# A change to a kernel

A Trainium2 kernel in raw Bass. Each change is traced through the code before it is run; then its result is given, and at the end why.

## The inputs

The reference program's inputs, by name, type and shape:

~~~text
x: float32 [8, 128, 256]
fside_S2_0: float32 [128]
ctx_2048: float32 [8, 128, 256]
L0_attn_W_q: float32 [256, 256]
L0_attn_W_kv: float32 [256, 256]
L0_attn_W_o: float32 [256, 256]
L0_xattn_k: float32 [16, 256]
L0_ffn_W1: float32 [8, 256, 512]
L0_ffn_b1: float32 [8, 512]
L0_ffn_W2: float32 [8, 512, 512]
L0_ffn_b2: float32 [8, 512]
L0_ffn_W3: float32 [8, 512, 256]
L0_ffn_b3: float32 [8, 256]
L0_ffn_Wg: float32 [256, 8]
L0_ffn_bg: float32 [8]
L1_attn_Wqa: float32 [256, 192]
L1_attn_Wqb: float32 [192, 2048]
L1_attn_Wkva: float32 [256, 128]
L1_attn_Wkvb: float32 [64, 3072]
L1_attn_Wo: float32 [2048, 256]
L1_xattn_wq: float32 [256, 256]
L1_xattn_bq: float32 [256]
L1_xattn_wkv: float32 [512, 256]
L1_xattn_bkv: float32 [512]
L1_xattn_wp: float32 [256, 256]
L1_xattn_bp: float32 [256]
L1_ffn_w_gate: float32 [1024, 256]
L1_ffn_w_up: float32 [1024, 256]
L1_ffn_w_down: float32 [256, 1024]
~~~

## The kernel

This version passes the check below. Parts that the changes do not touch are left out, as marked.

~~~python
from contextlib import ExitStack
import numpy as np
import concourse.bass as bass
from concourse import mybir
P = 128
NT = 8
D = 256
DC = D // P
NE = 8
FH = 512
FC = FH // P
CH = 8
HG = P // CH
SCALED_BY_VECTOR = 5
POOL_HALVES = 4
QUARTERS = 4
H4 = 16
QL = 192
S4 = float(np.float32(P) ** np.float32(-0.5))
SLOTS = 2 * P
# ... lines 21 to 26 stand in the diff
F32 = mybir.dt.float32
F16 = mybir.dt.float16
BF16 = mybir.dt.bfloat16
I32 = mybir.dt.int32
U32 = mybir.dt.uint32
EARLY = ("fourier", "inverse", "group8")
def shape_constants():
    n = np.arange(16)
    parts = {}
    parts["ident"] = np.eye(P)
    parts["upper"] = np.triu(np.ones((P, P)))
    parts["group8"] = np.kron(np.eye(HG), np.ones((CH, CH)))
    parts["ones"] = np.ones((P, P))
    f = np.zeros((D, 2, 16, 8))
    c = np.zeros((3, 16, 8, D))
    for h in range(16):
# ... lines 43 to 56 left out
    parts["cos"] = np.repeat(np.cos(ang), 2, axis=1)
    parts["sin"] = np.stack([-np.sin(ang), np.sin(ang)], axis=2).reshape(P, 64)
# ... lines 59 to 61 left out
    parts["spot"] = np.repeat((np.arange(P)[:, None] % 32 == np.arange(4)[None, :]).astype(np.float32), P, axis=1)
    parts["iota"] = np.tile(np.arange(16.0), (P, 1))
    parts["before"] = np.tile(np.tril(np.ones((NE, NE))).reshape(1, -1), (P, 1))
# ... lines 65 to 71 left out
def decoder_kernel(nc, a, out):
    with ExitStack() as ctx:
        named = {}
        def sem(name):
            if name not in named:
                named[name] = ctx.enter_context(nc.semaphore(name))
            return named[name]
        def sb(name, shape, dt=F32, scope=ctx):
            return scope.enter_context(nc.sbuf_tensor(name, shape, dt))
        bank = [ctx.enter_context(nc.psum_tensor(f"bank{k}", [P, 512], F32)) for k in range(8)]
        ncol = max(hi for _, hi in CONST_AT.values())
        nlate = min(CONST_AT[name][0] for name in EARLY)
        const = sb("const", [P, nlate])
        cst = {name: const[:, lo:hi] for name, (lo, hi) in CONST_AT.items() if name not in EARLY}
        x = sb("x", [P, NT, D])
        s2c = ExitStack()
        cx = sb("cx", [P, NT, D], F32, s2c)
        s2c.close()
        wo4a = sb("wo4a", [P, H4 // 2, D])
        wvo = wo4a
        sc = ExitStack()
        cxT = sb("cxT", [P, DC, NT, P], F32, sc)
        sc.close()
        sc = ExitStack()
        wab = sb("wab", [P, 3, 8, 64], F32, sc)
        sb("wab_rest", [P, 512], F32, sc)
        sc.close()
        sb("context_place", [P, DC, NT, P])
# ... lines 100 to 108 stand in the diff
        xsc = sb("xsc", [P, 3, NT])
        fws = sb("fws", [P, 4, 3])
        fsg = sb("fsg", [P, NT, 2])
        fsn = sb("fsn", [P, 2, 2])
        fsd = sb("fsd", [P, 2, 4])
        be = sb("be", [P, 2, 2, FC])
        bT = sb("bT", [P, 2 * NE * FC], F32)
        b3 = sb("b3", [NE, D], F32)
        wg = sb("wg", [P, DC, NE], F32)
        bg = sb("bg", [P, NE], F32)
        lg = sb("lg", [P, NT, NE], F32)
        gm = sb("gm", [P, NT], F32)
        gs = sb("gs", [P, 2, NT], F32)
        gw = sb("gw", [P, NT, NE], F32)
        top = sb("top", [P, NT, 8], F32)
        topi = sb("topi", [P, NT, 8], U32)
# ... lines 125 to 132 left out
        pos = sb("pos", [P, 2, NT], U32)
        eidg = sb("eidg", [P, 16, NE - 1], F32)
        eidf = sb("eidf", [P, 16], F32)
        eid = sb("eid", [P, 16], I32)
        comb = sb("comb", [P, NT, NE], F32)
        sx = ExitStack()
        xn = sb("xn", [P, NT, D], F32, sx)
# ... lines 140 to 158 left out
        cst.update({name: const12[:, lo - nlate:hi - nlate] for name, (lo, hi) in CONST_AT.items() if name in EARLY})
# ... lines 160 to 225 left out
        yg = sb("yg", [P, NT, 2, D], F32, sy)
# ... lines 227 to 242 left out
        q5T, q5r = xnT, xn
# ... lines 244 to 270 left out
        ys = nc.dram_tensor("expert_rows", (ET * SLOTS, D), F32, kind="Internal").ap()
# ... lines 272 to 291 left out
        def _(sp):
# ... lines 293 to 338 left out
            def rows_in(i, u):
                sp.dma_start(xg[:, u], xs[bass.ds(i * (2 * SLOTS) + SLOTS * u, SLOTS), :].rearrange("(b p) d -> p b d", p=P)).then_inc(sem(f"xg{u}_loaded"), 16)
            def rows_out(i, u):
                sp.wait_ge(sem("y_ready"), i * 2 + (u + 3))
                sp.dma_start(ys[bass.ds(i * (2 * SLOTS) + SLOTS * u, SLOTS), :].rearrange("(b p) d -> p b d", p=P), yb[:, u]).then_inc(sem(f"y{u}_stored"), 16)
            sp.wait_ge(sem("scattered"), 16 * 2 * NT)
            for j in range(2):
                rows_in(0, j)
            sp.wait_ge(sem("prep4_psum"), 8)
            sp.dma_start(wqa[:], a["L1_attn_Wqa"].rearrange("(c p) n -> p c n", p=P)).then_inc(sem("w4_loaded"), 16)
            sp.dma_start(wkva[:], a["L1_attn_Wkva"].rearrange("(c p) n -> p c n", p=P)).then_inc(sem("w4_loaded"), 16)
            sp.wait_ge(sem("w_split_dve"), 6)
            sp.dma_start(wqb[:, :, 1].rearrange("p c h n -> p c (h n)"), a["wqb_rope"].rearrange("p (c n) -> p c n", c=3)).then_inc(sem("w4_loaded"), 16)
            with sp.Fori(0, ET // 2 - 1) as i:
                for u in range(2):
                    sp.wait_ge(sem("xgT_psum"), i * 2 + (u + 1))
                    rows_in(i + 1, u)
                    rows_out(i, u)
            last = ET // 2 - 1
            sp.wait_ge(sem("xgT_psum"), ET - 2)
            rows_in(last + 1, 0)
            rows_out(last, 0)
# ... lines 361 to 367 stand in the diff
            with nc.allow_non_contiguous_dma(reason="one value per partition"):
                sp.dma_start(bq5[:], a["L1_xattn_bq"].rearrange("(c p) -> p c", p=P)).then_inc(sem("w5_loaded"), 16)
            sp.dma_start(bp5[:], a["L1_xattn_bp"].partition_broadcast(P)).then_inc(sem("w5_loaded"), 16)
            sp.dma_start(bv5[:], a["L1_xattn_bkv"][D:2 * D].partition_broadcast(P)).then_inc(sem("w5_loaded"), 16)
            with nc.allow_non_contiguous_dma(reason="one value per partition"):
                sp.dma_start(bk5[:], a["L1_xattn_bkv"][0:D].rearrange("(c p) -> p c", p=P)).then_inc(sem("w5_loaded"), 16)
            sp.wait_ge(sem("wab_moved"), 1)
            sp.dma_start(cxT[:].rearrange("p c t s -> p (c t s)"), a["ctxT"]).then_inc(sem("cxT_loaded"), 16)
            x_done(sp, 4, NT - 1)
            for i, (name, c) in enumerate((("L1_ffn_w_gate", 8), ("L1_ffn_w_up", 8), ("L1_ffn_w_down", 2))):
                sp.dma_start(fw[:, i, :].rearrange("p (c n) -> p c n", c=c), a[name].rearrange("(c p) n -> p c n", p=P)).then_inc(sem("w6_loaded"), 16)
            with sp.Fori(0, NT) as t:
                sp.wait_ge(sem("x6_added"), t + 3)
                sp.dma_start(out[bass.ds(t, 1)].rearrange("b s d -> s (b d)"), x[:, bass.ds(t, 1), :].rearrange("p t d -> p (t d)")).then_inc(sem("stored"), 16)
            sp.wait_ge(sem("stored"), 16 * NT)
        @block.gpsimd
        def _(pool):
# ... lines 385 to 387 left out
            def split_low(k):
# ... lines 389 to 394 left out
                for q in range(QUARTERS):
                    part = slice(cols.start + 512 * q, cols.start + 512 * q + 512)
                    last = nc.gpsimd.tensor_tensor(wsp[:, e, 1, part], wraw[:, half, 512 * q:512 * q + 512], wsp[:, e, 0, part], ALU.subtract)
# ... lines 398 to 415 left out
                for c in range(DC):
                    g = slice(CH * h, CH * h + CH)
                    nc.gpsimd.tensor_tensor(
                        kvp[:, h % 2, c, :].rearrange("p (b i j) -> p b i j", b=NT, i=CH),
                        xnT[:, c, :, g].unsqueeze(3).to_broadcast([P, NT, CH, CH]),
                        cxT[:, c, :, g].unsqueeze(2).to_broadcast([P, NT, CH, CH]),
                        ALU.mult).then_inc(sem("kvp_ready"), 1)
            for k in range(POOL_HALVES, 10):
                split_low(k)
            pool.wait_ge(sem("zero_filled"), 32)
            pool.wait_ge(sem("route_ready"), 4)
            for t in range(NT):
                for r in range(2):
                    pool.indirect_dma_start(xs[:, :], bass.IndirectOffsetOnAxis(ap=pos[:, r, t:t + 1], axis=0), xn[:, t, :], None).then_inc(sem("scattered"), 16)
            pool.wait_ge(sem("y0_stored"), 16 * (ET // 2 + 2))
# ... lines 431 to 437 stand in the diff
                cosb = cst["cos"].unsqueeze(1).to_broadcast([P, 4, 64])
                sinb = cst["sin"].rearrange("p (f two) -> p f two", two=2).unsqueeze(1).to_broadcast([P, 4, 32, 2])
                turned = rq[:, g % 2, 1].rearrange("p h (f two) -> p h f two", two=2)
                pool.wait_ge(sem("q4_copied"), i * 8 + (4 * u + g + 3))
                nc.gpsimd.tensor_tensor(rq[:, g % 2, 0], v, cosb, ALU.mult).then_inc(sem("rope_step"), 1)
                for two in range(2):
                    nc.gpsimd.tensor_tensor(turned[:, :, :, two], pairs[:, :, :, 1 - two], sinb[:, :, :, two], ALU.mult).then_inc(sem("rope_step"), 1)
                pool.wait_ge(sem("rope_step"), i * 24 + (3 * (4 * u + g) + 3))
                nc.gpsimd.tensor_tensor(v, rq[:, g % 2, 0], rq[:, g % 2, 1], ALU.add).then_inc(sem("roped"), 1)
            def divide(i, j):
                u, hs = j // 4, slice(4 * (j % 4), 4 * (j % 4) + 4)
                pool.wait_ge(sem("r4_ready"), i * 8 + (j + 1))
                nc.gpsimd.tensor_tensor(sm[:, u, hs, :], sm[:, u, hs, :],
# ... lines 451 to 464 stand in the diff
                pair4(i, i + 1 if i + 1 < NT // 2 else None)
            pool.wait_ge(sem("x4_added"), NT + 1)
            nc.gpsimd.memset(vpad[:].rearrange("p t h d -> p (t h d)"), 0.0).then_inc(sem("prep5_pool"), 1)
            nc.gpsimd.memset(n4[:].rearrange("p u n -> p (u n)"), 0.0).then_inc(sem("prep5_pool"), 1)
            pool.wait_ge(sem("prep5_pool"), 1)
            nc.gpsimd.memset(vpad[:, :, :, 16:17], 1.0).then_inc(sem("prep5_pool"), 1)
            pool.wait_ge(sem("scale5_ready"), 1)
            nc.gpsimd.tensor_tensor(sdiag[:], cst["ident"].unsqueeze(1).to_broadcast([P, NT, P]),
                                    xsc[:, 1, :].unsqueeze(2).to_broadcast([P, NT, P]), ALU.mult).then_inc(sem("prep5_pool"), 1)
            pool.wait_ge(sem("w5_loaded"), 112)
            pool.wait_ge(sem("xi_ready"), 1)
            nc.gpsimd.tensor_tensor(x[:], x[:], bp5[:].unsqueeze(1).to_broadcast([P, NT, D]), ALU.add).then_inc(sem("prep5_pool"), 1)
            pool.wait_ge(sem("prep5_pool"), 5)
            for t in range(NT):
                pool.wait_ge(sem("ot_ready"), t + 1)
                nc.gpsimd.tensor_tensor(x[:, t, :], x[:, t, :], ot[:, t % 2, :], ALU.add).then_inc(sem("x5_added"), 1)
        @block.scalar
# ... lines 482 to 495 stand in the diff
                    nc.scalar.copy(xnT[:, 0, 4 * half:4 * half + 4, :].rearrange("p t s -> p (t s)"), bank[2 * half][:]).then_inc(sem("xnT_act"), 1)
            def split_high(k):
# ... lines 498 to 504 stand in the diff
                act.wait_ge(sem("prep1_psum"), c + 2)
                nc.scalar.copy(toF[:, c, :], bank[5 + c][:]).then_inc(sem("prep1_ready"), 1)
            xnT_copies(1)
            def norms(half):
                act.wait_ge(sem("ss_done"), 4 * half + 4)
                cols = slice(P * half, P * half + P)
                nc.scalar.activation(sn[:, cols], ss[:, cols], ACT.Sqrt).then_inc(sem("norm_ready"), 1)
            for t in range(NT):
                act.wait_ge(sem("qk_psum"), t + 1)
                if t >= 2:
                    act.wait_ge(sem("ss_done"), t - 1)
                nc.scalar.activation(sq[:, t % 2, :], bank[t % 4][:], ACT.Square).then_inc(sem("sq_ready"), 1)
                nc.scalar.copy(qk[:, t, :], bank[t % 4][:]).then_inc(sem("qk_ready"), 1)
                if t == 3:
                    norms(0)
            act.wait_ge(sem("prep1_psum"), 4)
            nc.scalar.copy(toO[:, 0:2, :].rearrange("p c n -> p (c n)"), bank[7][:]).then_inc(sem("prep1_ready"), 1)
            act.wait_ge(sem("prep1_psum"), 5)
            nc.scalar.copy(toO[:, 2, :], bank[4][:, 0:D]).then_inc(sem("prep1_ready"), 1)
            nc.scalar.copy(identb[:], cst["ident"]).then_inc(sem("prep1_ready"), 1)
            norms(1)
            for t in range(NT):
                act.wait_ge(sem("kq_psum"), t + 1)
# ... lines 528 to 534 stand in the diff
            act.wait_ge(sem("zero_filled"), 32)
# ... lines 536 to 542 stand in the diff
            split_high(9)
            act.wait_ge(sem("route_ready"), 1)
            nc.scalar.activation(gw[:].rearrange("p t e -> p (t e)"), lg[:].rearrange("p t e -> p (t e)"), ACT.Exp).then_inc(sem("gate_act"), 1)
            split_high(10)
            split_high(11)
            for k in range(2):
                act.wait_ge(sem("gate_psum"), k + 4)
                nc.scalar.copy(combT[:, 4 * k:4 * k + 4, :].rearrange("p t s -> p (t s)"), bank[5 + k][0:NE, :]).then_inc(sem("gate_act"), 1)
            moves4 = list(prep4_moves())
            def prep(lo, hi):
                for k in range(lo, hi):
                    act.wait_ge(sem("prep4_psum"), k + 1)
                    nc.scalar.copy(*moves4[k]).then_inc(sem("prep4_act"), 1)
            prep(0, 2)
            split_high(12)
            prep(2, 4)
# ... lines 559 to 569 left out
            def hidden(layer, i, u):
                e = act.value_load(eid[0:1, bass.ds(i * 2 + u, 1)], min_val=0, max_val=NE - 1)
                nc.scalar.copy(be[:, layer - 1, u, :], bT[:, bass.ds(e * FC + 32 * (layer - 1), FC)]).then_inc(sem("bias_ready"), 1)
# ... lines 573 to 577 left out
                    for k in range(2):
                        last = nc.scalar.activation(hf[:, p, SLOTS * k:SLOTS * k + SLOTS], bank[2 * (layer - 1) + p][:, SLOTS * k:SLOTS * k + SLOTS],
                                                    ACT.Gelu, bias=be[:, layer - 1, u, 2 * p + k:2 * p + k + 1])
                    last.then_inc(sem(f"h{layer}_f32"), 1)
            def expert_out(i, u):
                act.wait_ge(sem("l3_psum"), i * 2 + (u + 1))
                act.wait_ge(sem(f"y{u}_stored"), i * 16 + 16)
                nc.scalar.copy(yb[:, u].rearrange("p b d -> p (b d)"), bank[4 + u][:]).then_inc(sem("y_ready"), 1)
            preload(ACT.Gelu)
            hidden(1, 0, 0)
            with act.Fori(0, ET // 2) as i:
                for u in range(2):
                    hidden(2, i, u)
                    hidden(1, i + u, 1 - u)
                    expert_out(i, u)
            hidden(2, ET // 2, 0)
# ... lines 594 to 607 stand in the diff
                nc.scalar.copy(ql0[:].rearrange("p u s -> p (u s)"), bank[0][:, 0:2 * P])
                nc.scalar.copy(ql1[:].rearrange("p u s -> p (u s)"), bank[0][:, 2 * P:4 * P]).then_inc(sem("lat_copied"), 1)
            def key_latents(i, u):
                act.wait_ge(sem("kv_psum"), i * 2 + (u + 1))
                nc.scalar.copy(kvT[:, u, :], bank[0][:, 0:P]).then_inc(sem("kvT_ready"), 1)
            def exps(i, u, g):
                act.wait_ge(sem("nm_ready"), i * 8 + (4 * u + g + 1))
                for h in range(4 * g, 4 * g + 4):
                    last = nc.scalar.activation(sm[:, u, h, :], sm[:, u, h, :], ACT.Exp, bias=nm[:, u, h:h + 1], accum_out=rsum[:, u, h:h + 1])
                last.then_inc(sem("exp_ready"), 1)
            def queries(i, j):
                u, g = j // 4, j % 4
                act.wait_ge(sem("q4_psum"), i * 8 + (j + 1))
                nc.scalar.copy(qs[:, u, 4 * g:4 * g + 4, :].rearrange("p h n -> p (h n)"), bank[1 + g % 2][:]).then_inc(sem("q4_copied"), 1)
            def pair4(i, after):
                for j in range(8):
# ... lines 624 to 629 left out
                    if after is not None:
                        if j == 0:
                            query_latents(after)
                        else:
                            queries(after, j - 1)
                    if j >= 2:
                        exps(i, (j - 2) // 4, (j - 2) % 4)
                if after is not None:
                    queries(after, 7)
                exps(i, 1, 2)
                exps(i, 1, 3)
                for u in range(2):
                    for k in range(2):
                        act.wait_ge(sem("pv_psum"), i * 4 + (2 * u + k + 1))
                        nc.scalar.copy(oT[:, u, 4 * k:4 * k + 4, :].rearrange("p h n -> p (h n)"), bank[7 if k == 0 else 0][:]).then_inc(sem("oT_ready"), 1)
                    if after is not None:
                        key_latents(after, u)
            query_latents(0)
# ... lines 648 to 658 stand in the diff
            queries(0, 5)
            xnT_pair(3)
            queries(0, 6)
# ... lines 662 to 668 stand in the diff
                act.wait_ge(sem("prep5_psum"), k + 1)
                for par in range(2):
                    nc.scalar.activation(kx2[:, c, 4 * half:4 * half + 4, par, :], bank[k][:].rearrange("p (t s) -> p t s", t=4), ACT.Identity,
                                         bias=bkm[:, c, par:par + 1], scale=cst["parity"][:, par:par + 1]).then_inc(sem("prep5_act"), 1)
            act.wait_ge(sem("prep5_psum"), 5)
            nc.scalar.copy(ewT[:].rearrange("p w c n -> p (w c n)"), bank[6][:].bitcast(BF16)).then_inc(sem("prep5_act"), 1)
            act.wait_ge(sem("prep5_psum"), 6)
            nc.scalar.copy(ewb[:], bank[7][:, 0:D]).then_inc(sem("prep5_act"), 1)
            def xiT_copy(s):
                act.wait_ge(sem("xiT_psum"), 2 * (s - 5) + 1)
                nc.scalar.copy(xiT[:, 0].rearrange("p t s -> p (t s)"), bank[4 if s == 5 else 0][:].bitcast(BF16)).then_inc(sem("xiT_ready"), 1)
            def magnitudes(k):
                act.wait_ge(sem("w6_loaded"), 48)
                nc.scalar.activation(fi[:, k, :], fw[:, k, :], ACT.Abs, accum_out=fws[:, 0, k:k + 1]).then_inc(sem("w6_magnitudes"), 1)
            def ternary_rounded(k):
                act.wait_ge(sem("w6_scale"), 1)
                nc.scalar.activation(fw[:, k, :], fw[:, k, :], ACT.Copy, bias=ROUND, scale=fws[:, 3, k:k + 1]).then_inc(sem("w6_rounded"), 1)
            for half in range(2):
                act.wait_ge(sem("prep5_psum"), half + 7)
                nc.scalar.copy(sx5[:, 4 * half:4 * half + 4, :].rearrange("p t s -> p (t s)"), bank[half][:]).then_inc(sem("prep5_act"), 1)
            xiT_copy(5)
            for k in range(4):
                half, c = k // 2, k % 2
                act.wait_ge(sem("q5r_ready"), k + 1)
                nc.scalar.activation(q5T[:, c, 4 * half:4 * half + 4, :].rearrange("p t s -> p (t s)"),
# ... lines 694 to 700 stand in the diff
            def exps5(p):
                if p >= 2:
                    act.wait_ge(sem("pv5_psum"), p - 1)
                for r in range(4):
                    act.wait_ge(sem("sT5_psum"), 4 * p + r + 1)
                    nc.scalar.activation(pT5[:, p % 2, r].rearrange("p j s -> p (j s)"), bank[4 + r][:], ACT.Exp).then_inc(sem("exp5_ready"), 1)
            def sums_out(p):
                act.wait_ge(sem("pv5_psum"), p + 1)
                nc.scalar.copy(oTs[:, p % 2, :], bank[4][:]).then_inc(sem("oTs_ready"), 1)
            def outputs5(p):
                act.wait_ge(sem("oiT_psum"), p + 1)
                nc.scalar.copy(oiT[:, p % 2].rearrange("p c s -> p (c s)"), bank[5][:, 0:P].bitcast(BF16)).then_inc(sem("oiT_ready"), 1)
            for p in range(NT):
                most_turned(p)
                exps5(p)
                sums_out(p)
                if p >= 1:
                    outputs5(p - 1)
                if p in (0, 1):
# ... lines 720 to 728 stand in the diff
                dst = fguT[:, k % 2, k // 2, :] if k < 4 else fdT[:, 4 * (k - 4):4 * (k - 4) + 4, :].rearrange("p c n -> p (c n)")
                nc.scalar.copy(dst, b16).then_inc(sem("w6T_ready"), 1)
            for k in range(6):
                ternary_copy(k)
            preload(ACT.Silu)
            act.wait_ge(sem("xn_scaled"), 1)
            for t in range(SCALED_BY_VECTOR, NT):
                nc.scalar.activation(xn[:, t, :], xn[:, t, :], ACT.Copy, bias=ROUND, scale=xsc[:, 2, t:t + 1]).then_inc(sem("xn_scaled"), 1)
            xiT_copy(6)
            def silu(i, u):
                act.wait_ge(sem("fsn_ready"), i * 2 + (u + 1))
                act.wait_ge(sem("gu_psum"), i * 4 + (2 * u + 1))
                for k in range(2):
                    nc.scalar.activation(fg[:, u, 512 * k:512 * k + 512], bank[2 * u + k][:], ACT.Silu, scale=fsn[:, u, 0:1]).then_inc(sem("silu_ready"), 1)
            def rounded(i, u):
                act.wait_ge(sem("f_step"), i * 10 + (5 * u + 5))
                nc.scalar.activation(fq[:, u, :], fh[:, u, :], ACT.Copy, bias=ROUND, scale=fsd[:, u, 2:3]).then_inc(sem("fq_ready"), 1)
# ... lines 746 to 748 left out
            silu(0, 0)
            silu(0, 1)
            rounded(0, 0)
            with act.Fori(0, NT // 2 - 1) as i:
                for u in range(2):
                    silu(i + 1, u)
                    rounded(i + u, 1 - u)
                    turned(i, u)
            rounded(NT // 2 - 1, 1)
            turned(NT // 2 - 1, 0)
            turned(NT // 2 - 1, 1)
        @block.vector
        def _(dve):
            own = [0]
            def then(ins):
# ... lines 764 to 772 stand in the diff
                then(nc.vector.tensor_tensor(r[:, 1], r[:, 0], tmp[:, 0], ALU.mult))
            def stats(s, t):
                x_done(dve, s - 1, t)
                nc.vector.bn_stats(st[:, t, :], x[:, t, :]).then_inc(sem("ln_stats"), 1)
            def layernorm(s):
# ... lines 778 to 795 stand in the diff
                    nc.vector.tensor_copy(xnT[:, 1, 4 * half:4 * half + 4, :].rearrange("p t s -> p (t s)"), bank[2 * half + 1][:]).then_inc(sem("xnT_dve"), 1)
            layernorm(1)
            xnT_copies(1)
            def square_sums(t):
                dve.wait_ge(sem("sq_ready"), t + 1)
                nc.vector.tensor_reduce(ss[:, 32 * t:32 * t + 32],
                                        sq[:, t % 2, :].rearrange("p (w a h k) -> p w h a k", w=2, a=2, k=8),
                                        AX.XY, ALU.add).then_inc(sem("ss_done"), 1)
            def inverse_norms(half):
                cols = slice(P * half, P * half + P)
                dve.wait_ge(sem("norm_ready"), half + 1)
                rsqrt_refined(ss[:, cols], sn[:, cols], rn[:, :, cols], nn[:, :, cols])
            def unit_coefficients(t):
                dve.wait_ge(sem("qk_ready"), t + 1)
                for w in range(2):
# ... lines 811 to 838 left out
            for k in range(4):
                two = slice(2 * k, 2 * k + 2)
                dve.wait_ge(sem("xn_ready"), NT + 2 * k + 2)
                nc.vector.scalar_tensor_tensor(wsk[:, two, :], xn[:, two, :], skip[:, 0:1], cx[:, two, :],
# ... lines 843 to 879 left out
            nc.vector.tensor_tensor(lg[:], lg[:], gm[:].unsqueeze(2).to_broadcast([P, NT, NE]), ALU.subtract).then_inc(sem("route_ready"), 1)
            dve.wait_ge(sem("gate_act"), 2)
            then(nc.vector.tensor_reduce(gs[:, 0, :], gw[:], AX.X, ALU.add))
            then(nc.vector.reciprocal(gs[:, 1, :], gs[:, 0, :]))
# ... lines 884 to 907 left out
            then(nc.vector.tensor_tensor(tri[:], cst["before"].rearrange("p (e f) -> p e f", e=NE), tl[:, 0, :].unsqueeze(1).to_broadcast([P, NE, NE]), ALU.mult))
            then(nc.vector.tensor_reduce(tl[:, 1, :], tri[:], AX.X, ALU.add))
            then(nc.vector.tensor_tensor(tl[:, 2, :], tl[:, 1, :], tl[:, 0, :], ALU.subtract))
# ... lines 911 to 915 left out
            nc.vector.tensor_copy(pos[:], posf[:]).then_inc(sem("route_ready"), 1)
# ... lines 917 to 920 left out
            def split_low(k):
                cols = slice(2048 * (k % 2), 2048 * (k % 2) + 2048)
                dve.wait_ge(sem("w_hi"), k - POOL_HALVES + 1)
                nc.vector.tensor_tensor(wsp[:, k // 2, 1, cols], wraw[:, k % 2, :], wsp[:, k // 2, 0, cols], ALU.subtract).then_inc(sem("w_split_dve"), 1)
# ... lines 925 to 935 left out
            def split_rows(i, u):
# ... lines 937 to 939 left out
                nc.vector.tensor_tensor(xgT[:, u, 1].rearrange("p c n -> p (c n)"), bank[6][:], xgT[:, u, 0].rearrange("p c n -> p (c n)"),
                                        ALU.subtract).then_inc(sem("xgT_split"), 1)
            def split_hidden(layer, i, u):
                h = h1 if layer == 1 else h2
                for p in range(2):
                    n = i * 4 + (2 * u + p)
                    hi = h[:, 0, 2 * p:2 * p + 2, :].rearrange("p f n -> p (f n)")
                    dve.wait_ge(sem(f"h{layer}_f32"), n + (1 + CREDIT))
                    nc.vector.tensor_copy(hi, hf[:, p, :]).then_inc(sem("h_hi"), 1)
                    dve.wait_ge(sem("h_hi"), i * 8 + (4 * u + 2 * layer + p - 1))
                    nc.vector.tensor_tensor(h[:, 1, 2 * p:2 * p + 2, :].rearrange("p f n -> p (f n)"), hf[:, p, :], hi, ALU.subtract).then_inc(sem(f"h{layer}_lo"), 1)
            split_rows(0, 0)
            split_rows(0, 1)
            split_hidden(1, 0, 0)
            with dve.Fori(0, ET // 2 - 1) as i:
                for u in range(2):
                    split_hidden(2, i, u)
                    split_hidden(1, i + u, 1 - u)
                    split_rows(i + 1, u)
            last = ET // 2 - 1
            split_hidden(2, last, 0)
            split_hidden(1, last, 1)
            split_rows(last + 1, 0)
            split_hidden(2, last, 1)
            split_hidden(1, last + 1, 0)
            split_hidden(2, last + 1, 0)
# ... lines 966 to 972 stand in the diff
                            stats(4, t)
                        else:
                            then(add)
            def add_tile(i, u):
                dve.wait_ge(sem("out4_psum"), i * 2 + (u + 1))
                xt = x[:, bass.ds(i * 2 + u, 1), :].rearrange("p t d -> p (t d)")
                nc.vector.tensor_tensor(xt, xt, bank[7][:, 0:D], ALU.add).then_inc(sem("x4_added"), 1)
            def project_head(p):
                dve.wait_ge(sem("o_psum"), p + 1)
                heads = bank[1][:].rearrange("p (h d) -> p h d", h=H4)
                then(nc.vector.reciprocal(i5[:, p % 2, :].unsqueeze(2), heads[:, :, 16:17]))
                nc.vector.tensor_tensor(o5[:, p % 2, :].rearrange("p (h d) -> p h d", h=H4), heads[:, :, 0:16],
                                        i5[:, p % 2, :].unsqueeze(2).to_broadcast([P, H4, 16]), ALU.mult).then_inc(sem("o5_read"), 1)
                dve.wait_ge(sem("o5_read"), p + 1)
            def project_rest(p):
                then(nc.vector.tensor_reduce(osc[:, p, 0:1], o5[:, p % 2, :], AX.X, ALU.max, apply_absolute_value=True))
                then(nc.vector.tensor_scalar(osc[:, p, 1:2], osc[:, p, 0:1], 1.0 / 127.0, 1e-8, ALU.mult, ALU.max))
                then(nc.vector.reciprocal(osc[:, p, 2:3], osc[:, p, 1:2]))
# ... lines 991 to 994 left out
                nc.vector.tensor_scalar(oi[:, p % 2, :], oq[:, p % 2, :], -127.0, None, ALU.max).then_inc(sem("oi_ready"), 1)
            def rope_k(i, u):
                kv = bank[0][:, P:2 * P]
                pe_ = kv[:, 64:128].rearrange("p (f two) -> p f two", two=2)
                sn_ = cst["sin"].rearrange("p (f two) -> p f two", two=2)
                turned = rk[:, 1].rearrange("p (f two) -> p f two", two=2)
                dve.wait_ge(sem("kvn_psum"), i * 2 + (u + 1))
                nc.vector.tensor_copy(kvr[:, u, 0:64], kv[:, 0:64]).then_inc(sem("rk_step"), 1)
                nc.vector.tensor_tensor(rk[:, 0], kv[:, 64:128], cst["cos"], ALU.mult).then_inc(sem("rk_step"), 1)
                for two in range(2):
                    nc.vector.tensor_tensor(turned[:, :, two], pe_[:, :, 1 - two], sn_[:, :, two], ALU.mult).then_inc(sem("rk_step"), 1)
                dve.wait_ge(sem("rk_step"), i * 8 + (4 * u + 4))
                nc.vector.tensor_tensor(kvr[:, u, 64:128], rk[:, 0], rk[:, 1], ALU.add).then_inc(sem("kvr_ready"), 1)
            dve.sem_inc(sem("s4_masked"), 2)
            dve.sem_inc(sem("pT_ready"), 2)
# ... lines 1010 to 1016 stand in the diff
                then(nc.vector.tensor_scalar(dst_scale, largest, 1.0 / 127.0, 1e-8 if floor else EPS, ALU.mult, ALU.max if floor else ALU.add))
                then(nc.vector.reciprocal(dst_inverse, dst_scale))
            def quantise_weights(part):
                ew4 = ew[:].rearrange("p w c n -> p (w c) n")
                if part == 0:
                    dve.wait_ge(sem("w5_loaded"), 112)
                    then(nc.vector.tensor_reduce(esc[:, 0, :], ew4, AX.X, ALU.max, apply_absolute_value=True))
                    scales(esc[:, 1, :], esc[:, 2, :], esc[:, 0, :], True)
                elif part == 1:
                    for k in range(4):
                        if k >= DC:
                            then(nc.vector.tensor_scalar(ediag[:, k - DC, :], cst["ident"], esc[:, 1, k:k + 1], None, ALU.mult))
                        then(nc.vector.tensor_scalar(eqf[:, k, :], ew4[:, k, :], esc[:, 2, k:k + 1], ROUND, ALU.mult, ALU.add))
                elif part == 2:
                    then(nc.vector.tensor_scalar(eqf[:], eqf[:], -ROUND, 127.0, ALU.add, ALU.min))
# ... lines 1032 to 1034 left out
            def invert(i, j):
                u, g = steps[j]
                dve.wait_ge(sem("exp_ready"), i * 8 + (j + 1))
                nc.vector.reciprocal(rinv[:, u, 4 * g:4 * g + 4], rsum[:, u, 4 * g:4 * g + 4]).then_inc(sem("r4_ready"), 1)
            def pair4(i, after):
# ... lines 1040 to 1054 left out
                if after is None:
# ... lines 1056 to 1058 left out
                for u in range(2):
                    if after is not None:
                        rope_k(after, u)
# ... lines 1062 to 1070 left out
            def quantise_x(s, low):
                dve.wait_ge(sem("xn_ready"), NT * s)
                then(nc.vector.tensor_reduce(xsc[:, 0, :], xn[:], AX.X, ALU.max, apply_absolute_value=True))
                scales(xsc[:, 1, :], xsc[:, 2, :], xsc[:, 0, :], s == 5)
                dve.sem_inc(sem("xn_scaled" if s == 6 else "scale5_ready"), 1)
                burst(nc.vector.tensor_scalar(xn[:, t, :], xn[:, t, :], xsc[:, 2, t:t + 1], ROUND, ALU.mult, ALU.add)
# ... lines 1077 to 1079 left out
                then(nc.vector.tensor_scalar(xn[:], xn[:], -ROUND, 127.0, ALU.add, ALU.min))
                nc.vector.tensor_scalar(xi[:], xn[:], low, None, ALU.max).then_inc(sem("xi_ready"), 1)
# ... lines 1082 to 1115 left out
            for p in range(NT + 2):
# ... lines 1117 to 1123 left out
                if p == 2:
                    dve.wait_ge(sem("w6_psum"), 1)
                    then(nc.vector.tensor_scalar(fws[:, 2, :], bank[2][:, 0:3], 1.0 / (1024 * D), EPS, ALU.mult, ALU.add))
                    nc.vector.reciprocal(fws[:, 3, :], fws[:, 2, :]).then_inc(sem("w6_scale"), 1)
# ... lines 1128 to 1136 left out
            def scales6(i, u):
                nc.vector.tensor_copy(fsn[:, u, :], fsg[:, bass.ds(i * 2 + u, 1), :].rearrange("p t w -> p (t w)")).then_inc(sem("fsn_ready"), 1)
            def gated(i, u):
# ... lines 1140 to 1150 left out
                step(4, nc.vector.tensor_scalar(fsd[:, u, 1:2], fsd[:, u, 0:1], 1.0 / 127.0, EPS, ALU.mult, ALU.add))
                nc.vector.reciprocal(fsd[:, u, 2:3], fsd[:, u, 1:2]).then_inc(sem("f_step"), 1)
# ... lines 1153 to 1158 left out
            def add_down(i, u):
                dve.wait_ge(sem("down_psum"), i * 2 + (u + 1))
                xt = x[:, bass.ds(i * 2 + u, 1), :].rearrange("p t d -> p (t d)")
# ... lines 1162 to 1186 left out
        def _(pe):
            ident = cst["ident"]
            def transposes(s):
                for half in range(2):
                    for c in range(DC):
                        pe.wait_ge(sem("xn_ready"), NT * (s - 1) + 4 * half + 4)
                        for k in range(4):
                            last = nc.tensor.transpose(bank[2 * half + c][:, P * k:P * k + P], xn[:, 4 * half + k, P * c:P * c + P], ident)
# ... lines 1195 to 1325 left out
            def expert_weights(e, cols, chunks):
                return [wsp[:, bass.ds(e, 1), part, cols].rearrange("p e (c n) -> p (e c) n", c=chunks) for part in range(2)]
# ... lines 1328 to 1356 left out
            def expert_of(i, u):
                return pe.value_load(eid[0:1, bass.ds(i * 2 + u, 1)], min_val=0, max_val=NE - 1)
# ... lines 1359 to 1382 left out
            def turn_pair(i):
                pe.wait_ge(sem("xn_ready"), 3 * NT + 2 * i + 2)
                for c in range(DC):
                    for k in range(2):
                        last = nc.tensor.transpose(bank[3 + i][:, 2 * P * c + P * k:2 * P * c + P * k + P], xn[:, 2 * i + k, P * c:P * c + P], ident)
                last.then_inc(sem("xnT_psum"), 1)
            def latents(i):
                two = bass.ds(i * 2, 2)
# ... lines 1391 to 1394 left out
            def key_latents(i, u):
                t = bass.ds(i * 2 + u, 1)
# ... lines 1397 to 1449 left out
            def values(i, u, after):
                pe.wait_ge(sem("x4_added"), i * 2 + (u + 1))
                if after is None:
                    pe.wait_ge(sem("oT_ready" if u else "kT_ready"), i * 4 + 2 if u else i + 1)
                elif u == 0:
                    pe.wait_ge(sem("lat_copied"), after + 1)
                else:
                    pe.wait_ge(sem("kvr_ready"), after * 2 + 1)
# ... lines 1458 to 1463 left out
            def output(i, u, lo, hi):
                pe.wait_ge(sem("oT_ready"), i * 4 + (2 * u + 1 + (lo >= 4)))
                for j in range(lo, hi):
                    last = nc.tensor.matmul(bank[7][:, 0:D], oT[:, u, j, :], wvo[:, j, :], start=(j == 0), stop=(j == H4 // 2 - 1))
                if hi == H4 // 2:
                    last.then_inc(sem("out4_psum"), 1)
            def pair4(i, after):
# ... lines 1471 to 1473 left out
                if after is not None:
                    pe.wait_ge(sem("kT_ready"), i + 1)
                    latents(after)
                for j in range(1, 8):
# ... lines 1478 to 1480 left out
                    if after is not None:
                        if j % 2:
                            queries_low(after, j - 1)
                        queries_high(after, j - 1)
# ... lines 1485 to 1487 left out
                if after is not None:
                    queries_high(after, 7)
                turn_p(i, 1, 0)
                values(i, 0, after)
                turn_p(i, 1, 1)
                turn_p(i, 1, 2)
                if after is not None:
                    pe.wait_ge(sem("oT_ready"), i * 4 + 2)
                    key_latents(after, 0)
                turn_p(i, 1, 3)
                if after is not None:
                    turn_kv(after, 0)
                output(i, 0, 0, 4)
                output(i, 0, 4, 8)
                values(i, 1, after)
                output(i, 1, 0, 4)
                if after is not None:
                    pe.wait_ge(sem("oT_ready"), i * 4 + 4)
                    key_latents(after, 1)
                output(i, 1, 4, 6)
                if after is not None:
                    turn_kv(after, 1)
# ... lines 1510 to 1687 left out
            def gate_up(i, u, before):
                for k in range(4):
                    if k == 2 and before is not None:
                        pe.wait_ge(sem("f_step"), before[0] * 10 + (5 * before[1] + 2))
                    for ic in range(DC):
                        last = nc.tensor.matmul(bank[2 * u + k if k < 2 else 2 + k][:], xiT[:, ic, bass.ds(i * 2 + u, 1), :].rearrange("p t s -> p (t s)"),
# ... lines 1694 to 1754 left out
~~~

## The check

Each version is built for the chip and then run in the instruction-level simulator with its race detector on. The run must end, and the outputs must be finite and agree with the reference within bounds. A version can fail by a data race, a semaphore race, a deadlock, NaN or inf, wrong values, a read of memory that it has not written, or a refusal by the build. The simulator fills memory that was never written with NaN and refuses most reads of bytes that still belong to an earlier tile.

## Change 1, to the kernel above

~~~diff
--- before.py
+++ after.py
@@ -21,6 +21,7 @@
 ET = 2 * NT * P // SLOTS + NE - 1
 ROUND = 12582912.0
 EPS = 1e-5
+HALF_BITS = 1597463007.0
 ALU = mybir.AluOpType
 ACT = mybir.ActivationFunctionType
 AX = mybir.AxisListType
@@ -100,9 +101,8 @@
         st = sb("st", [P, NT, 6])
         mv = sb("mv", [P, NT, 2])
         ve = sb("ve", [P, NT])
-        sd = sb("sd", [P, NT])
         unread = sb("unread", [1, 1])
-        rs = sb("rs", [P, NT, 2])
+        rs = sb("rs", [P, 2, NT])
         nw = sb("nw", [P, 2, NT])
         b12 = sb("b12", [2 * NE * FC, P], F32)
         identb = sb("identb", [P, P], BF16)
@@ -361,7 +361,7 @@
             rows_out(last, 1)
             rows_out(last + 1, 0)
             sp.wait_ge(sem("l3_psum"), ET)
-            sp.wait_ge(sem(f"gathered{NT // 2 - 1}"), 16 * 4)
+            sp.wait_ge(sem(f"gathered{NT - 1}"), 16 * 2)
             for i, name in enumerate(("L1_xattn_wq", "L1_xattn_wp")):
                 sp.dma_start(ew[:, i], a[name].rearrange("(c p) n -> p c n", p=P)).then_inc(sem("w5_loaded"), 16)
             sp.dma_start(wkvT[:], a["wkvT"].rearrange("(c p) n -> p c n", p=P)).then_inc(sem("w5_loaded"), 16)
@@ -431,7 +431,7 @@
             pool.wait_ge(sem("y1_stored"), 16 * (ET // 2 + 1))
             for t in range(NT):
                 for r in range(2):
-                    pool.indirect_dma_start(yg[:, t, r, :], None, ys[:, :], bass.IndirectOffsetOnAxis(ap=pos[:, r, t:t + 1], axis=0)).then_inc(sem(f"gathered{t // 2}"), 16)
+                    pool.indirect_dma_start(yg[:, t, r, :], None, ys[:, :], bass.IndirectOffsetOnAxis(ap=pos[:, r, t:t + 1], axis=0)).then_inc(sem(f"gathered{t}"), 16)
             def rope_q(i, u, g):
                 v = qs[:, u, 4 * g:4 * g + 4, 64:128]
                 pairs = v.rearrange("p h (f two) -> p h f two", two=2)
@@ -451,14 +451,15 @@
                                         rinv[:, u, hs].unsqueeze(2).to_broadcast([P, 4, P]), ALU.mult).then_inc(sem("p4_ready"), 1)
             def pair4(i, after):
                 for j in range(8):
-                    if after is not None and j >= 1:
-                        rope_q(after, (j - 1) // 4, (j - 1) % 4)
                     if j >= 2:
                         divide(i, j - 2)
-                if after is not None:
-                    rope_q(after, 1, 3)
+                        if after is not None:
+                            rope_q(after, (j - 2) // 4, (j - 2) % 4)
                 divide(i, 6)
                 divide(i, 7)
+                if after is not None:
+                    rope_q(after, 1, 2)
+                    rope_q(after, 1, 3)
             for j in range(8):
                 rope_q(0, j // 4, j % 4)
             for i in range(NT // 2):
@@ -482,14 +483,6 @@
         def _(act):
             def preload(function):
                 nc.scalar.activation(unread[:], cst["ident"][0:1, 0:1], function)
-            def deviation(n, lo=0, hi=NT):
-                act.wait_ge(sem("ln_var"), n)
-                if n < 4:
-                    nc.scalar.activation(sd[:, lo:hi], ve[:, lo:hi], ACT.Sqrt).then_inc(sem("ln_sd"), 1)
-                else:
-                    nc.scalar.activation(sd[:, lo:hi], ve[:, lo:hi], ACT.Ln).then_inc(sem("ln_log"), 1)
-                    act.wait_ge(sem("ln_log"), n - 3)
-                    nc.scalar.activation(rs[:].rearrange("p t k -> p k t")[:, 0, lo:hi], sd[:, lo:hi], ACT.Exp, scale=-0.5).then_inc(sem("ln_sd"), 1)
             def xnT_copies(s):
                 for half in range(2):
                     act.wait_ge(sem("xnT_psum"), 4 * (s - 1) + 2 * half + 1)
@@ -498,7 +491,7 @@
                 e, half = k // 2, k % 2
                 act.wait_ge(sem("w_loaded_odd" if half else "w_loaded_even"), (16 if half else 32) * (e + 1))
                 nc.scalar.copy(wsp[:, e, 0, 2048 * half:2048 * half + 2048], wraw[:, half, :]).then_inc(sem("w_hi"), 1)
-            deviation(1)
+            preload(ACT.Sqrt)
             act.wait_ge(sem("prep1_psum"), 1)
             nc.scalar.copy(woT[:].rearrange("p c n -> p (c n)"), bank[4][:]).then_inc(sem("prep1_ready"), 1)
             for c in range(DC):
@@ -528,7 +521,6 @@
                 if t >= 4:
                     act.wait_ge(sem("products_ready"), t - 3)
                 nc.scalar.copy(kqT[:, t % 4, :], bank[4 + t % 4][:]).then_inc(sem("kqT_ready"), 1)
-            deviation(2)
             xnT_copies(2)
             for k in range(POOL_HALVES, 6):
                 split_high(k)
@@ -536,7 +528,6 @@
             split_high(6)
             act.wait_ge(sem("gate_psum"), 1)
             nc.scalar.copy(bT[:], bank[4][:, 0:64]).then_inc(sem("gate_act"), 1)
-            deviation(3)
             split_high(7)
             xnT_copies(3)
             split_high(8)
@@ -594,14 +585,12 @@
             expert_out(ET // 2, 0)
             act.wait_ge(sem("w_split_dve"), 6)
             nc.scalar.copy(wqb[:, :, 0].rearrange("p c h n -> p c (h n)"), wab[:].rearrange("p c h n -> p c (h n)")).then_inc(sem("wab_moved"), 1)
-            preload(ACT.Ln)
+            preload(ACT.Exp)
             def xnT_pair(i):
                 act.wait_ge(sem("xnT_psum"), 12 + i + 1)
                 nc.scalar.copy(xnT[:, :, 2 * i:2 * i + 2, :].rearrange("p c t s -> p c (t s)"),
                                bank[3 + i][:].rearrange("p (c n) -> p c n", c=DC)).then_inc(sem("xnT_act"), 1)
-            deviation(4, 0, 2)
             xnT_pair(0)
-            deviation(5, 2, 4)
             act.sem_inc(sem("q4_copied"), 2)
             def query_latents(i):
                 act.wait_ge(sem("lat_psum"), i + 1)
@@ -648,11 +637,9 @@
             xnT_pair(1)
             queries(0, 0)
             key_latents(0, 0)
-            deviation(6, 4, 6)
             queries(0, 1)
             queries(0, 2)
             xnT_pair(2)
-            deviation(7, 6, 8)
             queries(0, 3)
             queries(0, 4)
             key_latents(0, 1)
@@ -662,7 +649,6 @@
             queries(0, 7)
             for i in range(NT // 2):
                 pair4(i, i + 1 if i + 1 < NT // 2 else None)
-            deviation(8)
             act.wait_ge(sem("bkm_ready"), 1)
             for k in range(4):
                 c, half = k // 2, k % 2
@@ -694,7 +680,6 @@
                                      q5r[:, 2 * k:2 * k + 2, :].rearrange("p t s -> p (t s)"), ACT.Identity,
                                      bias=bq5[:, c:c + 1], scale=esc[:, 1, c:c + 1]).then_inc(sem("prep5_act"), 1)
             magnitudes(0)
-            preload(ACT.Exp)
             def most_turned(p):
                 act.wait_ge(sem("nT_psum"), p + 1)
                 nc.scalar.copy(n4s[:, p % 2, :], bank[0][:, 0:P]).then_inc(sem("nT_ready"), 1)
@@ -720,9 +705,7 @@
                     magnitudes(p + 1)
                 if 3 <= p < 6:
                     ternary_rounded(p - 3)
-            preload(ACT.Sqrt)
             outputs5(NT - 1)
-            deviation(9)
             def ternary_copy(k):
                 act.wait_ge(sem("w6T_psum"), k + 1)
                 b16 = bank[2 + k][:].bitcast(BF16)
@@ -764,9 +747,15 @@
                 own[0] += 1
                 ins.then_inc(sem("dve_own"), 1)
                 dve.wait_ge(sem("dve_own"), own[0])
+            def inverse_root(v, r, tmp):
+                then(nc.vector.tensor_scalar(r[:, 0].bitcast(I32), v.bitcast(I32), -0.5, HALF_BITS, ALU.mult, ALU.add))
+                for k in range(3):
+                    old, new = r[:, k % 2], r[:, 1 - k % 2]
+                    then(nc.vector.tensor_tensor(tmp[:, 0], old, old, ALU.mult))
+                    then(nc.vector.scalar_tensor_tensor(tmp[:, 1], tmp[:, 0], -0.5, v, ALU.mult, ALU.mult))
+                    then(nc.vector.scalar_tensor_tensor(new, tmp[:, 1], 1.5, old, ALU.add, ALU.mult))
             def rsqrt_refined(v, root, r, tmp):
-                if root is not None:
-                    then(nc.vector.reciprocal(r[:, 0], root))
+                then(nc.vector.reciprocal(r[:, 0], root))
                 then(nc.vector.tensor_tensor(tmp[:, 0], r[:, 0], r[:, 0], ALU.mult))
                 then(nc.vector.tensor_tensor(tmp[:, 1], tmp[:, 0], v, ALU.mult))
                 then(nc.vector.tensor_scalar(tmp[:, 0], tmp[:, 1], -0.5, 1.5, ALU.mult, ALU.add))
@@ -778,18 +767,16 @@
                 for t in range(NT):
                     if s == 1 or (s in (5, 6) and t >= NT - 2):
                         stats(s, t)
-                normalise(s, s if s < 4 else s + 3, 0, NT)
-            def normalise(s, n, lo, hi):
+                normalise(s, 0, NT)
+            def normalise(s, lo, hi):
                 for t in range(lo, hi):
                     dve.wait_ge(sem("ln_stats"), NT * (s - 1) + t + 1)
                     nc.vector.bn_aggr(mv[:, t, :], st[:, t, :]).then_inc(sem("ln_mean"), 1)
                 dve.wait_ge(sem("ln_mean"), NT * (s - 1) + hi)
-                nc.vector.tensor_scalar(ve[:, lo:hi], mv[:, lo:hi, 1], EPS, None, ALU.add).then_inc(sem("ln_var"), 1)
-                dve.wait_ge(sem("ln_sd"), n)
-                r2 = rs[:].rearrange("p t k -> p k t")
-                rsqrt_refined(ve[:, lo:hi], sd[:, lo:hi] if n < 4 else None, r2[:, :, lo:hi], nw[:, :, lo:hi])
+                then(nc.vector.tensor_scalar(ve[:, lo:hi], mv[:, lo:hi, 1], EPS, None, ALU.add))
+                inverse_root(ve[:, lo:hi], rs[:, :, lo:hi], nw[:, :, lo:hi])
                 for t in range(lo, hi):
-                    nc.vector.tensor_scalar(xn[:, t, :], x[:, t, :], mv[:, t, 0:1], rs[:, t, 1:2], ALU.subtract, ALU.mult).then_inc(sem("xn_ready"), 1)
+                    nc.vector.tensor_scalar(xn[:, t, :], x[:, t, :], mv[:, t, 0:1], rs[:, 1, t:t + 1], ALU.subtract, ALU.mult).then_inc(sem("xn_ready"), 1)
             def xnT_copies(s):
                 for half in range(2):
                     dve.wait_ge(sem("xnT_psum"), 4 * (s - 1) + 2 * half + 2)
@@ -966,7 +953,7 @@
             def add_experts(i):
                 for t in range(2 * i, 2 * i + 2):
                     for r in range(2):
-                        dve.wait_ge(sem(f"gathered{i}"), 16 * 4)
+                        dve.wait_ge(sem(f"gathered{t}"), 16 * 2)
                         add = nc.vector.scalar_tensor_tensor(x[:, t, :], yg[:, t, r, :], top[:, t, r:r + 1], x[:, t, :], ALU.mult, ALU.add)
                         if r:
                             add.then_inc(sem("x3_added"), 1)
@@ -1010,7 +997,7 @@
             dve.sem_inc(sem("x4_added"), 1)
             for i in range(NT // 2):
                 add_experts(i)
-                normalise(4, 4 + i, 2 * i, 2 * i + 2)
+                normalise(4, 2 * i, 2 * i + 2)
                 if i >= 2:
                     rope_k(0, i - 2)
             def scales(dst_scale, dst_inverse, largest, floor):
~~~

### Trace

1. The hunks in order.
- `HALF_BITS` is a new constant.
- `sd` is dropped, and `rs` goes from `[P, NT, 2]` to `[P, 2, NT]`.
- SP's wait becomes `gathered{NT - 1}` at 32.
- Pool's gathers increment `gathered{t}`.
- Pool's `pair4` puts `divide` ahead of `rope_q`, one rope later.
- ACT loses `deviation` and all its calls (`ln_var`, `ln_sd`, `ln_log`). `preload(ACT.Sqrt)` replaces `deviation(1)`, `preload(ACT.Ln)` becomes `preload(ACT.Exp)`, and two later preloads go.
- DVE gains `inverse_root`, and `rsqrt_refined` loses its None case.
- `normalise` becomes DVE only and reads `rs[:, 1, t:t + 1]`.
- `add_experts` waits for `gathered{t}` at 32.

2. Arithmetic of `inverse_root`. The seed is `v.bitcast(I32)` times -0.5 plus 1597463007, written as I32. The Trainium skill's VectorE page says the compute is fp32, with integers exact only below 2^24. For v = 1 the bits are 1065353216, and the result is about 1064786399, rounded to a multiple of 64. Read as fp32 that is about 0.966. The rounding costs a few units in 2^23, far below the seed error. The value is positive and below 2^31, so it fits I32.

3. Newton trips:
- k=0 has old = `r[:, 0]` and new = `r[:, 1]`.
- k=1 goes from 1 to 0.
- k=2 goes from 0 to 1.

Each forms tmp0 = old², tmp1 = -0.5·tmp0·v, new = (tmp1 + 1.5)·old. The error goes from about 3.4% to 0.17%, to about 5e-6, to fp32 noise. The last write is `r[:, 1]`, which is what `rs[:, 1, t:t + 1]` reads. Wrong values are not found here.

4. Shapes and legality. `rs[:, :, lo:hi]` is [P, 2, n], `r[:, 0]` is [P, n], and `ve[:, lo:hi]` and `tmp[:, 0]` match. The bitcast keeps 4 bytes. All operands are SBUF and start on partition 0, so the VectorE page's quadrant hazard does not arise. The scalar operand `rs[:, 1, t:t + 1]` is [P, 1].

5. Is each intermediate ordered on DVE? `then` increments `dve_own` and waits for `own[0]` after `ve`, after the seed and after all nine Newton instructions. `normalise` is called from Python loops, not inside `Fori`, so the absolute count holds. The following `tensor_scalar` starts after the wait on the last `new`. This closes.

6. Gather counts. For each t, r = 0 and 1 each add 16, so `gathered{t}` ends at 32. `add_experts` waits for 32, the full total, before reading either row. The old semaphore took 4·16 = 64 per pair. No partial count is accepted, so the DMA page's warning about shared counts does not bite.

7. SP's wait. It formerly counted the gathers of tiles 6 and 7, and now counts those of 7 only. Could `ew` or `wkvT` overwrite something gather 6 still uses? The placement of `ew` is left out. The old wait did not count tiles 0 to 5 either, so the printed lines show no special role for tile 6. This stays undecided and carries little weight.

8. Pool order. For j = 2..7 the order is divide(j-2), rope(j-2). Then come divide 6, divide 7, rope 6, rope 7. Ropes still run 0..7, so `rope_step` at `i * 24 + (3 * (4 * u + g) + 3)` and `q4_copied` keep their counts. Can it deadlock? `divide(i, 0)` needs `r4_ready`, from `exp_ready`, from ACT's `exps(i, 0, 0)`, which follows `queries(after, 1)`. That waits for `q4_psum`, not `roped`. `divide(i, 6)` needs `exps(i, 1, 2)` after `queries(after, 7)`, again on `q4_psum`. No printed wait on this path asks for a rope. PE's waits on this path are left out, so the cycle is not established.

9. Removed ordering through ACT. DVE formerly waited for `ln_sd`, hence for earlier ACT work.
- For s=2, `unit_coefficients` still waits for `qk_ready`, so the reads of banks 0 to 3 are complete before DVE moves on.
- For s=3, stage 2's result depends on the `xnT` copies before `x_done` lets `stats` run.
- For s=4, `xn` is rewritten after `gathered0`. Pool issued that gather after the `y0_stored` wait, whose chain passes SP's wait for all scatters.
- For s=6, ACT's reads of `q5r` feed `q5T`, which feeds the outputs that `x_done` awaits.

The printed chains close these.

10. The start of ACT. With `deviation` gone, the block's text is `def preload`, `def xnT_copies`, `def split_high`, then `preload(ACT.Sqrt)`, then `act.wait_ge(sem("prep1_psum"), 1)`. The two hunks and the lines between them cover this stretch completely. The preload is therefore ACT's first instruction, with no wait in front of it.

11. What does it read? `nc.scalar.activation(unread[:], cst["ident"][0:1, 0:1], function)` reads 4 bytes of `const`, partition 0. "ident" is not in `EARLY`, so it lies in `const`, an SBUF tensor that must be filled from outside. The engines run their own streams and meet only through semaphores, as the Trainium skill's architecture overview states. Before the change, `deviation(1)` stood there. It waited for `ln_var` and read `ve`, not `const`. The first printed ACT read of `cst["ident"]` was the `identb` copy, behind `prep1_psum` 5.

12. Does anything else order that load? The load itself is in left-out lines, most naturally SP's opening lines in the same block. If it sits there, SP's DMA and ACT's first instruction are unordered. The DMA page gives about 2 µs before completion, while ACT can start at once, so the bytes are probably unwritten when read. Only a load completed before the block would save it, and no printed line shows one. The later `preload(ACT.Exp)` follows long chains and is safe. `unread` is never consumed, so the value itself cannot harm an output.

13. Weighing. The arithmetic, gather counts and Pool order hold. The leading fault is the unwaited read of `const` by `preload(ACT.Sqrt)` against the DMA that fills it. The expected report is a data race between that DMA write and the ACT read. A report of an unwritten read at the same place is the alternative. The left-out load lines keep some chance of a pass.

Verdict before the run: it fails with a data race (chance of passing: 27 in 100).

### Result

The version read memory that it had not written, or went out of bounds.

~~~text
RuntimeError: Attempt to read data for sbuf tensor const (id: 6) accessed memory that's uninitialized
~~~

## Trying a fix

Steps 10 to 12 found this fault. The message's `const (id: 6)` is the tensor behind `cst["ident"][0:1, 0:1]`, which `preload(ACT.Sqrt)` reads as ACT's first instruction. The preload needs a wait ordered after the load of `const`.

~~~diff
--- before.py
+++ after.py
@@ -492,5 +492,4 @@
                 act.wait_ge(sem("w_loaded_odd" if half else "w_loaded_even"), (16 if half else 32) * (e + 1))
                 nc.scalar.copy(wsp[:, e, 0, 2048 * half:2048 * half + 2048], wraw[:, half, :]).then_inc(sem("w_hi"), 1)
-            preload(ACT.Sqrt)
             act.wait_ge(sem("prep1_psum"), 1)
             nc.scalar.copy(woT[:].rearrange("p c n -> p (c n)"), bank[4][:]).then_inc(sem("prep1_ready"), 1)
@@ -499,4 +498,5 @@
                 nc.scalar.copy(toF[:, c, :], bank[5 + c][:]).then_inc(sem("prep1_ready"), 1)
             xnT_copies(1)
+            preload(ACT.Sqrt)
             def norms(half):
                 act.wait_ge(sem("ss_done"), 4 * half + 4)
~~~

`xnT_copies(1)` waits for `xnT_psum`, and PE's transposes behind it take `ident` as an operand, so `const` has landed before the moved preload reads it. The preload still precedes `norms(0)`. No semaphore count changes. The remaining risk is a fault that this early stop hid: the Pool order against PE's left-out waits, SP's narrower `gathered7` wait, or an ordering that went away with `ln_sd`. These weigh moderately. Chance of passing: 77 in 100.

The patched version passed the check.

The patched version passes, which bears out the missing wait; it was not run on a chip. The move cures the fault and adds no wait. That `xnT_psum` follows the load of `const` rests on left-out lines: the printed `transposes` takes `ident`, but neither its increment nor PE's wait for the load is shown. It gives up the preload's place ahead of ACT's first copies. The removed line and the insertion were tested only together.

## Why change 1 failed

The architecture overview of the Trainium skill gives the rule: engines run in parallel and synchronize only through semaphores. The check refuses most reads of unwritten memory, that of an activation like this one among them. Before the change `deviation(1)` stood in this place; it waited for `ln_var` and read `ve`, so it did not touch those bytes.

By the printed code a chip would take no harm: the result goes to `unread`, which no printed line reads. A chip was not run.

The trace in hindsight. Steps 10 to 12 reached the line. The error is in step 13, which ranked "a data race" first and put the unwritten read second. Step 12 had already said that the DMA page puts completion at about 2 µs while ACT "can start at once", so the bytes are "probably unwritten when read". Combined with the check's own rule about memory never written, the read standing as ACT's first instruction pointed to a read of memory that the version has not written. The trace gave no reason for ranking the race report ahead of the refusal of the read.

Step 2 also understates the rounding as "a few units in 2^23". For v = 1 the constant 1597463007 rounds up by 33 to 1597463040, and the seed is 1064786432, which is 33 units off. That remains far below the 3.4% seed error, so step 3's conclusion stands. Step 9 overstates in saying that "the printed chains close these": those for stages 3 and 6 run through `x_done` and PE lines that are left out.

The patched version keeps the Newton code, the gather counts and the Pool order, and it passed. Step 7's doubt about SP's wait was left open; that wait is the same in the patched version.

To carry over. When a removed block held the first wait on an engine, check what the instruction now first there reads, even one whose result is thrown away. If a DMA fills those bytes, nothing waits for it and the read comes before the bytes land, expect this simulator to report an unwritten read, as here, or a race.
